# A change to a kernel

A Trainium2 kernel in Tile for eight cores. Each change is traced through the code before it is run; then its result is given, and at the end why.

## The inputs

From the reference program:

~~~python
kernel_name = 'mk_adaln_ffn_d2_seqx_r8_6ee376'
~~~

The reference program's inputs, by name, type and shape, before any split over the cores:

~~~text
x: bfloat16 [32, 128, 128]
fside_BxS_0: bfloat16 [32, 128]
cond_1024: bfloat16 [32, 128]
L0_cond_coeffs: bfloat16 [3, 3, 3]
L0_ffn_Wg: bfloat16 [128, 8]
L0_ffn_bg: bfloat16 [8]
L0_ffn_W1: bfloat16 [8, 128, 256]
L0_ffn_b1: bfloat16 [8, 256]
L0_ffn_W2: bfloat16 [8, 256, 128]
L0_ffn_b2: bfloat16 [8, 128]
L1_cond_Wx: bfloat16 [128, 128]
L1_cond_Wh: bfloat16 [128, 128]
L1_cond_b: bfloat16 [128]
L1_ffn_ln_scale: bfloat16 [128]
L1_ffn_ln_bias: bfloat16 [128]
L1_ffn_gate_w: bfloat16 [8, 128]
L1_ffn_Wg: bfloat16 [8, 128, 256]
L1_ffn_Wu: bfloat16 [8, 128, 256]
L1_ffn_Wd: bfloat16 [8, 256, 128]
L1_ffn_sWg: bfloat16 [128, 256]
L1_ffn_sWu: bfloat16 [128, 256]
L1_ffn_sWd: bfloat16 [256, 128]
~~~

## The kernel

This version passes the check below.

~~~python
import numpy as np
import ml_dtypes
from concourse import mybir
F32 = mybir.dt.float32
BF = mybir.dt.bfloat16
FP16 = mybir.dt.float16
AF = mybir.ActivationFunctionType
OP = mybir.AluOpType
AX = mybir.AxisListType
E = 8
D = 128
NB = 32
W = 2 * NB
SWEEPS = 5
TOL = 2.0 ** -9
POOL_E = (4, 5)
def input_shard_spec():
    b = ("core_a", "core_b", "hbm")
    return {
        "x": (b, None, None),
        "fside_BxS_0": (b, None),
        "cond_1024": (b, None),
    }
def _bc(ap, n):
    return ap.unsqueeze(len(ap.shape)).to_broadcast(list(ap.shape) + [n])
def _top2_gates(nc, pool, pre, lg, inv_t, eps, gt, w):
    v = nc.vector
    t3 = lambda n: pool.tile([128, 2, E], F32, name=pre + n)
    t2 = lambda n: pool.tile([128, 2], F32, name=pre + n)
    z, s2, rd = t2("z"), t2("s2"), t2("rd")
    mx, d, th, sel, den, ex, es = (t3(n) for n in "mx d th sel den ex es".split())
    for r in range(2):
        v.max(out=mx[:, r, :], in_=lg[:, r, :])
    yield
    w.tensor_tensor(d[:], lg, _bc(mx[:, :, 0], E), OP.subtract)
    yield
    v.tensor_tensor(sel[:], lg, _bc(mx[:, :, 1], E), OP.is_ge)
    yield
    nc.scalar.activation(th[:], d[:], AF.Tanh, scale=0.5 * inv_t)
    yield
    v.tensor_scalar(den[:], th[:], -1.0, 1.0, OP.mult, OP.add)
    yield
    v.reciprocal(den[:], den[:])
    w.tensor_scalar(ex[:], th[:], 1.0, None, OP.add)
    yield
    w.tensor_tensor(ex[:], ex[:], den[:], OP.mult)
    yield
    w.tensor_tensor(es[:], ex[:], sel[:], OP.mult)
    yield
    v.tensor_reduce(z[:], ex[:], AX.X, OP.add)
    v.tensor_reduce(s2[:], es[:], AX.X, OP.add)
    yield
    v.scalar_tensor_tensor(rd[:], z[:], float(eps), s2[:], OP.mult, OP.add)
    yield
    v.reciprocal(rd[:], rd[:])
    yield
    w.tensor_tensor(gt, es[:], _bc(rd[:], E), OP.mult)
    yield
def kernel(tc, ins, outs):
    nc = tc.nc
    out = outs[0]
    v, s, pe, g = nc.vector, nc.scalar, nc.tensor, nc.gpsimd
    const_np = np.zeros((128, 152), ml_dtypes.bfloat16)
    const_np[:, :128] = np.eye(128)
    mask_np = np.zeros((128, 12), np.float32)
    for n in range(4):
        for a in range(3):
            for b in range(3):
                r = n * 9 + a * 3 + b
                mask_np[r, 0:4] = (a >= 1, a == 0, a == 2, a != 2)
                mask_np[r, 4:8] = (b >= 1, b == 0, b == 2, b != 2)
                mask_np[r, 8 + n] = 1
    const_np[:, 128:152] = mask_np.view(ml_dtypes.bfloat16)
    const_d = nc.inline_tensor(const_np, "constbf")
    with tc.sbuf_pool(name="const", bufs=1) as cp, tc.sbuf_pool(name="work", bufs=1) as wp, \
            tc.sbuf_pool(name="rot", bufs=3) as rp, tc.psum_pool(name="ps", bufs=1) as pp:
        def bank(i, shape=(128, 512), dt=F32, name="bk"):
            return pp.tile(list(shape), dt, name=name, tag=f"k{i}", bufs=1)
        s.preload_act_table(AF.Gelu)
        f, c = ins["fside_BxS_0"], ins["cond_1024"]
        FC = [cp.tile([36, 128], BF, name=f"FC{i}") for i in range(2)]
        nc.sync.dma_start(out=FC[1][:], in_=c[:, :].unsqueeze(1).to_broadcast([4, 9, 128]))
        CT = cp.tile([128, 152], BF, name="CT")
        nc.scalar.dma_start(out=CT[:], in_=const_d[:])
        nc.sync.dma_start(out=FC[0][:], in_=f[:, :].unsqueeze(1).to_broadcast([4, 9, 128]))
        I = CT[:, 0:128]
        mk = CT[0:36, 128:152].bitcast(F32)
        cf = cp.tile([36, 3], BF, name="cf")
        nc.gpsimd.dma_start(
            out=cf[:], in_=ins["L0_cond_coeffs"][:, :, :].rearrange("a b c -> (a b) c").unsqueeze(0).to_broadcast([4, 9, 3])
        )
        X = [cp.tile([128, 2, D], BF, name=f"X{h}") for h in range(2)]
        xv_ = [ins["x"][2 * h:2 * h + 2, :, :].flatten().rearrange("(p r d) -> p r d", p=128, r=2) for h in range(2)]
        Wx = cp.tile([128, 128], BF, name="Wx")
        Wh = cp.tile([128, 128], BF, name="Wh")
        nc.scalar.dma_start(out=X[0][:], in_=xv_[0])
        nc.scalar.dma_start(out=Wx[:], in_=ins["L1_cond_Wx"][:, :])
        dz = cp.tile([128, 512], BF, name="dz")
        v.memset(dz[:], 0.0)
        bpad = cp.tile([128, 128], BF, name="bpad")
        v.memset(bpad[:], 0.0)
        bgp = cp.tile([128, 2, E], BF, name="bgp")
        v.memset(bgp[:], 0.0)
        nc.gpsimd.dma_start(out=bpad[0:1, :], in_=ins["L1_cond_b"][:].unsqueeze(0))
        nc.gpsimd.dma_start(out=X[1][:], in_=xv_[1])
        W1 = cp.tile([128, E, 256], BF, name="W1")
        W2 = cp.tile([128, E, 2, D], BF, name="W2")
        w1v = ins["L0_ffn_W1"][:, :, :].rearrange("e d h -> d e h")
        w2v = ins["L0_ffn_W2"][:, :, :].rearrange("e (p c) d -> p e c d", c=2)
        b1r = cp.tile([8, 256], BF, name="b1r")
        b2r = cp.tile([8, D], BF, name="b2r")
        nc.sync.dma_start(out=Wh[:], in_=ins["L1_cond_Wh"][:, :])
        nc.sync.dma_start(out=W1[:, 0:4, :], in_=w1v[:, 0:4, :])
        nc.sync.dma_start(out=b1r[:], in_=ins["L0_ffn_b1"][:, :])
        nc.sync.dma_start(out=W2[:, 0:4], in_=w2v[:, 0:4])
        nc.sync.dma_start(out=W1[:, 4:8, :], in_=w1v[:, 4:8, :])
        nc.sync.dma_start(out=W2[:, 4:8], in_=w2v[:, 4:8])
        nc.sync.dma_start(out=b2r[:], in_=ins["L0_ffn_b2"][:, :])
        Wg0 = cp.tile([128, E], BF, name="Wg0")
        nc.gpsimd.dma_start(out=Wg0[:], in_=ins["L0_ffn_Wg"][:, :])
        nc.gpsimd.dma_start(out=bgp[0:1, :, :], in_=ins["L0_ffn_bg"][:].unsqueeze(0).to_broadcast([2, E]).unsqueeze(0))
        hc4 = cp.tile([4, 128], BF, name="hc4")
        nc.gpsimd.dma_start(out=hc4[:], in_=c[:, :])
        gwr = cp.tile([8, 128], BF, name="gwr")
        nc.gpsimd.dma_start(out=gwr[:], in_=ins["L1_ffn_gate_w"][:, :])
        lnr = cp.tile([2, 128], BF, name="lnr")
        nc.gpsimd.dma_start(out=lnr[0:1, :], in_=ins["L1_ffn_ln_scale"][:].unsqueeze(0))
        nc.gpsimd.dma_start(out=lnr[1:2, :], in_=ins["L1_ffn_ln_bias"][:].unsqueeze(0))
        Wg = cp.tile([128, 9, 256], BF, name="Wg")
        Wu = cp.tile([128, 9, 256], BF, name="Wu")
        Wd = cp.tile([128, 9, 2, D], BF, name="Wd")
        nc.gpsimd.dma_start(out=Wg[:, 8, :], in_=ins["L1_ffn_sWg"][:, :])
        nc.gpsimd.dma_start(out=Wu[:, 8, :], in_=ins["L1_ffn_sWu"][:, :])
        nc.gpsimd.dma_start(out=Wd[:, 8], in_=ins["L1_ffn_sWd"][:, :].rearrange("(p c) d -> p c d", c=2))
        nc.gpsimd.dma_start(out=Wg[:, 0:8, :], in_=ins["L1_ffn_Wg"][:, :, :].rearrange("e d h -> d e h"))
        nc.gpsimd.dma_start(out=Wu[:, 0:8, :], in_=ins["L1_ffn_Wu"][:, :, :].rearrange("e d h -> d e h"))
        nc.gpsimd.dma_start(out=Wd[:, 0:8], in_=ins["L1_ffn_Wd"][:, :, :].rearrange("e (p c) d -> p e c d", c=2))
        e0 = cp.tile([128, 128], BF, name="e0")
        v.memset(e0[:], 0.0)
        v.memset(e0[0:1, :], 1.0)
        ones16 = cp.tile([128, 256], BF, name="ones16")
        v.memset(ones16[:], 1.0)
        one1 = cp.tile([128, 1], F32, name="one1")
        v.memset(one1[:], 1.0 / 128)
        mh = cp.tile([128, 2], F32, name="mh")
        g.memset(mh[:], -0.5)
        m128 = cp.tile([128, 128], F32, name="m128")
        g.memset(m128[:], 1.0 / 128)
        F36 = cp.tile([36, 3, 128], BF, name="F36")
        G36 = cp.tile([36, 2, 256], BF, name="G36")
        b1T = cp.tile([128, 2, 8], F32, name="b1T")
        h0T = cp.tile([128, 4], FP16, name="h0T")
        class Half:
            pass
        a, b = Half(), Half()
        for h, z in enumerate((a, b)):
            z.h = h
            z.xT = cp.tile([128, 256], BF, name=f"xT{h}")
            z.dW = cp.tile([128, 256], BF, name=f"dW{h}")
            z.gt0 = cp.tile([128, 2, E], F32, name=f"gtA{h}")
            z.gt1 = cp.tile([128, 2, E], F32, name=f"gtB{h}")
            z.yT = cp.tile([128, 256], BF, name=f"yT{h}")
            z.xp = cp.tile([128, 256], FP16, name=f"xp{h}")
            z.H = cp.tile([128, 256], FP16, name=f"H{h}")
            z.ends = [cp.tile([128, 2, NB + 1], FP16, name=f"end{h}{i}") for i in range(2)]
            z.mine = cp.tile([128, 2, D], BF, name=f"mine{h}")
            z.oes = {}
        y1 = [wp.tile([36, 128], BF, name=f"y1{i}") for i in range(2)]
        y2 = [wp.tile([36, 128], BF, name=f"y2{i}") for i in range(2)]
        def warm(n, k=0):
            wz = bank(k, name="wz")
            for _ in range(n):
                pe.matmul(wz[:], dz[:, 0:128], dz[:], start=True, stop=True)
        def powers():
            s.activation(y1[0][:], FC[0][:], AF.Identity, scale=mk[:, 0:1], bias=mk[:, 1:2])
            s.activation(y2[0][:], FC[0][:], AF.Identity, scale=mk[:, 2:3], bias=mk[:, 3:4])
            v.tensor_scalar(y1[1][:], FC[1][:], mk[:, 4:5], mk[:, 5:6], OP.mult, OP.add)
            v.tensor_scalar(y2[1][:], FC[1][:], mk[:, 6:7], mk[:, 7:8], OP.mult, OP.add)
            gtab(0)
            gtab(1)
            for i in (2, 1, 0):
                v.scalar_tensor_tensor(F36[:, i, :], y1[0][:], cf[:, i:i + 1], y2[0][:], OP.mult, OP.mult)
        def gtab(n):
            gv = G36[:, n // 2].rearrange("p (c n q) -> p n c q", c=2, n=2)[:, n % 2]
            v.scalar_tensor_tensor(gv, y1[1][:].rearrange("p (q c) -> p c q", c=2), mk[:, 8 + n:9 + n],
                                   y2[1][:].rearrange("p (q c) -> p c q", c=2), OP.mult, OP.mult)
        def transp(z):
            wps = bank((1, 4)[z.h], (128, 256), BF, name="wps")
            for r in range(2):
                pe.transpose(wps[:, r * 128:(r + 1) * 128], X[z.h][:, r, :], I)
            s.copy(z.xT[:], wps[:])
        def cond(z):
            h = z.h
            P01 = bank(6, (128, 2, 256), name="P01")
            P2 = bank(5, (128, 256), name="P2")
            for i in (2, 1, 0):
                pe.matmul(P2[:] if i == 2 else P01[:, i, :], F36[:, i, :], G36[:, h, :], start=True, stop=True)
            yield
            ta = wp.tile([128, 256], F32, name=f"ta{h}")
            v.tensor_tensor(ta[:], z.xT[:], P2[:], OP.mult)
            yield
            v.tensor_tensor(ta[:], ta[:], P01[:, 1, :], OP.add)
            yield
            v.tensor_tensor(ta[:], ta[:], z.xT[:], OP.mult)
            yield
            v.tensor_tensor(z.dW[:], ta[:], P01[:, 0, :], OP.add)
            yield
        def router0(z):
            h = z.h
            lp = bank(7, (128, 2, E), name="lp")
            pe.matmul(lp[:].rearrange("p r e -> p (r e)"), e0[:], bgp[:].rearrange("p r e -> p (r e)"), start=True,
                      stop=False, skip_group_check=True)
            for r in range(2):
                pe.matmul(lp[:, r, :], z.dW[:, r * 128:(r + 1) * 128], Wg0[:], start=False, stop=r == 1,
                          skip_group_check=True)
            lg = wp.tile([128, 2, E], F32, name=f"lg{h}")
            v.tensor_copy(lg[:], lp[:])
            yield
            yield from _top2_gates(nc, wp, f"a{h}", lg[:], 1.0 / 5.0, 1e-9, z.gt0[:], v)
            z.gb = wp.tile([128, 2, E], BF, name=f"gb0{h}")
            v.tensor_copy(z.gb[:], z.gt0[:])
            yield
        def gates_t(z):
            gTp = bank(5 if z.h == 0 else 2, (8, 256), name="gTp")
            for r in range(2):
                pe.matmul(gTp[:, r * 128:(r + 1) * 128], z.gb[:, r, :], I, start=True, stop=True)
            z.gT = wp.tile([8, 256], BF, name=f"gT{z.h}")
            v.tensor_copy(z.gT[:], gTp[:])
        def up0(z, e):
            z.u[e] = bank(e % 2, (128, 2, 256), name="u")
            z.hh[e] = rp.tile([128, 2, 256], BF, name="h0", tag="h0")
            for cc in range(2):
                pe.matmul(z.u[e][:, cc, :], W1[:, e, cc::2], z.dW[:], start=True, stop=True)
        def gelu0(z, e, cc):
            s.activation(z.hh[e][:, cc, :], z.u[e][:, cc, :], AF.Gelu, bias=b1T[:, cc, e:e + 1])
        def down0(z, e):
            if e >= 6:
                z.oe[e] = bank(((3, 4), (4, 0))[z.h][e - 6], (128, 2, D), name="oe")
                dst = z.oe[e]
            else:
                if e % 2 == 0:
                    z.oe[e] = bank(((3, 4, 2), (3, 4, 3))[z.h][e // 2], (128, 2, 2, D), name="oe")
                dst = z.oe[e - e % 2][:, e % 2]
            hh = z.hh.pop(e)
            for r in range(2):
                for cc in range(2):
                    pe.matmul(dst[:, r, :], hh[:, cc, r * 128:(r + 1) * 128], W2[:, e, cc, :],
                              start=cc == 0, stop=cc == 1)
        def prod0(z, e):
            n = 1 if e >= 6 else 2
            z.pr[e] = rp.tile([128, n, 2, D], BF, name="pr", tag="pr")
            gv_ = z.gt0[:, :, e:e + n].rearrange("p r e -> p e r")
            src = z.oe.pop(e)[:]
            v.tensor_tensor(z.pr[e][:], src.unsqueeze(1) if n == 1 else src, _bc(gv_, D), OP.mult)
        def accum0(z, e):
            if z.yp is None:
                z.yp = bank(7, (128, 256), name="yp")
            pr = z.pr.pop(e)
            for k in range(1 if e >= 6 else 2):
                for r in range(2):
                    pe.matmul(z.yp[:, r * 128:(r + 1) * 128], pr[:, k, r, :], I, start=e + k + r == 0, stop=False,
                              skip_group_check=True)
        def experts0(z):
            z.yp, z.u, z.hh, z.oe, z.pr = None, {}, {}, {}, {}
            up0(z, 0)
            yield
            prods = ({3: (0,), 4: (2,), 6: (4,)}, {4: (0,), 5: (2,), 6: (4,)})[z.h]
            for e in range(E):
                gelu0(z, e, 0)
                if e + 1 < E:
                    up0(z, e + 1)
                if e == (6, 7)[z.h]:
                    gates_t(z)
                if e == 6:
                    accum0(z, 0)
                if e == 7:
                    down0(z, 6)
                    prod0(z, 6)
                    accum0(z, 2)
                yield
                gelu0(z, e, 1)
                z.u.pop(e)
                if 0 < e < 7:
                    down0(z, e - 1)
                for p in prods.get(e, ()):
                    prod0(z, p)
                if e == 7:
                    down0(z, 7)
                    prod0(z, 7)
                yield
        def tail0(z):
            accum0(z, 4)
            yield
            pe.matmul(z.yp[:], b2r[:], z.gT[:], start=False, stop=False, skip_group_check=True)
            accum0(z, 6)
            yield
            accum0(z, 7)
            yv, pv = classes(z.yT[:]), classes(z.yp[:])
            for ch in range(2):
                v.tensor_copy(yv[:, ch], pv[:, ch])
            z.ps = sweep_bank(z, False, 5 if z.h == 0 else 2)
            yield
            for ch in range(2):
                pe.matmul(z.ps[:, 2 * ch:2 * ch + 2], Wx[:], yv[:, ch], start=False, stop=False, skip_group_check=True)
            yield
            xp = bank(6 if z.h == 0 else 1, (128, 256), name="xp")
            pe.matmul(xp[:], Wx[:], z.xT[:], start=True, stop=False)
            pe.matmul(xp[:], bpad[:], ones16[:], start=False, stop=False)
            pe.matmul(xp[:], Wx[:], z.yT[:], start=False, stop=True)
            v.tensor_scalar(z.xp[:], xp[:], 60000.0, -60000.0, OP.min, OP.max)
            yield
        def classes(ap):
            return ap.rearrange("p (c n q ch) -> p ch c n q", c=2, n=2, ch=2)
        def sweep_bank(z, stop, k):
            ps = bank(k, (128, 8, 2, NB), name="step")
            xv = classes(z.xT[:])
            for ch in range(2):
                pe.matmul(ps[:, 2 * ch:2 * ch + 2], Wx[:], xv[:, ch], start=ch == 0, stop=False, skip_group_check=True)
            pe.matmul(ps[:, 0:4], bpad[:], ones16[:], start=False, stop=stop, skip_group_check=True)
            return ps
        def cls(ap, k):
            return ap.rearrange("p (c n q ch) -> p c ch n q", c=2, n=2, ch=2)[:, k % 2, k // 2]
        def steps(z, ps, prev, last, end, mid=None):
            for k in range(4):
                if prev is not None:
                    pe.matmul(ps[:, k], Wh[:], prev, start=False, stop=True, skip_group_check=True)
                if last:
                    dst = cls(z.H[:], k)
                elif k == 3:
                    dst = end[:, :, 1:1 + NB]
                else:
                    st = rp.tile([128, 2, NB], FP16, name="st", tag=f"st{z.h}")
                    dst = st[:]
                s.activation(dst, ps[:, k], AF.Tanh)
                prev = dst
                if k == 2 and mid:
                    mid()
                yield
        def guess(z):
            yield from steps(z, sweep_bank(z, True, 2 + z.h), None, False, z.ends[1])
        def fill(z, k):
            ps = bank(k, (128, 8, 2, NB), name="step")
            xv = classes(z.xp[:])
            for ch in range(2):
                pe.matmul(ps[:, 2 * ch:2 * ch + 2], I, xv[:, ch], start=ch == 0, stop=False, skip_group_check=True)
            return ps
        def rnn(z):
            def mid():
                z.nps = fill(z, (6, 5)[w % 2])
            for w in range(SWEEPS):
                yield from steps(z, z.ps, z.ends[(w + 1) % 2][:, :, 0:NB], w == SWEEPS - 1, z.ends[w % 2],
                                 mid if w < SWEEPS - 1 else None)
                z.ps = z.nps
        def verify(zs):
            d = wp.tile([128, 2, 2, NB - 1], F32, name="vd")
            for z in zs:
                v.tensor_tensor(d[:, z.h], cls(z.H[:], 3)[:, :, 0:NB - 1], z.ends[SWEEPS % 2][:, :, 1:NB], OP.subtract)
                yield
            cn = wp.tile([128, 1], F32, name="vc")
            v.tensor_reduce(cn[:], d[:].rearrange("p h n q -> p (h n q)"), AX.X, OP.max, apply_absolute_value=True)
            v.tensor_scalar(cn[:], cn[:], TOL, None, OP.is_le)
            yield
            vp = bank(7, (1, 1), name="vp")
            pe.matmul(vp[:], cn[:], m128[:, 0:1], start=True, stop=True)
            bad = wp.tile([1, 1], mybir.dt.int32, name="bad")
            v.tensor_scalar(bad[:], vp[:], 1.0, None, OP.is_lt)
            a.flag = nc.values_load(bad[:], skip_runtime_bounds_check_because="only compared with 0")
            yield
        def redo(zs):
            with tc.If(a.flag != 0):
                for z in zs:
                    st = z.ends[SWEEPS % 2]
                    with tc.For_i(0, NB, 1):
                        ps = fill(z, 7)
                        prev = st[:, :, 0:NB]
                        for k in range(4):
                            pe.matmul(ps[:, k], Wh[:], prev, start=False, stop=True, skip_group_check=True)
                            prev = cls(z.H[:], k)
                            s.activation(prev, ps[:, k], AF.Tanh)
                        v.tensor_copy(st[:, :, 1:1 + NB], prev)
                    drain(router1(z, 7, v))
                    sa = wp.tile([128, 2, D], F32, name=f"fa{z.h}")
                    yb = bank(7, (128, 2, D), name="fy")
                    for r in range(2):
                        pe.matmul(yb[:, r, :], z.yT[:, r * 128:(r + 1) * 128], I, start=True, stop=True)
                    v.tensor_copy(sa[:], yb[:])
                    fg = wp.tile([128, 2, 256], BF, name=f"fg{z.h}")
                    ft = wp.tile([128, 2, 256], BF, name=f"ft{z.h}")
                    for e in range(9 - z.h):
                        gp = bank(7, (128, 2, 256), name="fgp")
                        for cc in range(2):
                            pe.matmul(gp[:, cc, :], Wg[:, e, cc::2], z.H[:], start=True, stop=True)
                        s.activation(fg[:], gp[:], AF.Silu)
                        up = bank(7, (128, 2, 256), name="fup")
                        for cc in range(2):
                            pe.matmul(up[:, cc, :], Wu[:, e, cc::2], z.H[:], start=True, stop=True)
                        v.tensor_tensor(ft[:], fg[:], up[:], OP.mult)
                        po = bank(7, (128, 2, D), name="fo")
                        for r in range(2):
                            for cc in range(2):
                                pe.matmul(po[:, r, :], ft[:, cc, r * 128:(r + 1) * 128], Wd[:, e, cc, :],
                                          start=cc == 0, stop=cc == 1)
                        for r in range(2):
                            if e == 8:
                                v.tensor_tensor(sa[:, r, :], sa[:, r, :], po[:, r, :], OP.add)
                            else:
                                v.scalar_tensor_tensor(sa[:, r, :], po[:, r, :], z.gt1[:, r, e:e + 1], sa[:, r, :],
                                                       OP.mult, OP.add)
                    if z.h == 0:
                        v.tensor_tensor(z.mine[:], sa[:], X[0][:], OP.add)
                        continue
                    hi, lo = fg[:, 0, :], fg[:, 1, :]
                    sv = sa[:].rearrange("p r d -> p (r d)")
                    v.tensor_copy(hi, sv)
                    v.tensor_tensor(lo, sv, hi, OP.subtract)
                    accf = z.acc[:].rearrange("p r d -> p (r d)")
                    pe.matmul(accf, I, hi, start=True, stop=False, skip_group_check=True)
                    pe.matmul(accf, I, lo, start=False, stop=False, skip_group_check=True)
                    v.memset(z.gt1[:], 0.0)
                    for p in z.pend:
                        v.memset(p[:], 0.0)
        def consts1():
            cps = bank(2, name="cps")
            gwp, lnp = cps[:, 0:8], cps[:, 8:10]
            pe.matmul(gwp, gwr[:], I[0:8, 0:8], start=True, stop=True)
            pe.matmul(lnp, lnr[:], I[0:2, 0:2], start=True, stop=True)
            gw = cp.tile([128, 8], F32, name="gw")
            v.tensor_copy(gw[:], gwp)
            ln = cp.tile([128, 2], F32, name="ln")
            v.tensor_copy(ln[:], lnp)
            gs = cp.tile([128, 8], F32, name="gs")
            v.tensor_scalar(gs[:], gw[:], ln[:, 0:1], None, OP.mult)
            lnb = cp.tile([128, 128], F32, name="lnb")
            v.tensor_copy(lnb[:], ln[:, 1:2].to_broadcast([128, 128]))
            yield
            cps = bank(3, name="cps")
            mean_p, cb_p = cps[:, 16:24], cps[:, 24:32]
            pe.matmul(mean_p, m128[:], gs[:], start=True, stop=True)
            pe.matmul(cb_p, lnb[:], gw[:], start=True, stop=True)
            gc = cp.tile([128, 8], F32, name="gc")
            v.tensor_tensor(gc[:], gs[:], mean_p, OP.subtract)
            v.tensor_copy(Rt[:, 0:8], gc[:])
            v.tensor_tensor(Rt[:, 9:17], gc[:], Rt[:, 0:8], OP.subtract)
            v.memset(Rt[:, 8:9], 1.0 / 128)
            v.tensor_copy(cb[:], cb_p)
            yield
        Rt = cp.tile([128, 17], BF, name="Rt")
        cb = cp.tile([128, 8], F32, name="cb")
        def router1(z, k, w):
            h = z.h
            hsq = wp.tile([128, 256], F32, name=f"hsq{h}")
            v.tensor_tensor(hsq[:], z.H[:], z.H[:], OP.mult)
            yield
            rl = bank(k, (128, 2, 10), name="rl")
            for r in range(2):
                cs = slice(r * 128, (r + 1) * 128)
                pe.matmul(rl[:, r, 0:9], z.H[:, cs], Rt[:, 0:9], start=r == 0, stop=False, skip_group_check=True)
                pe.matmul(rl[:, r, 0:8], z.H[:, cs], Rt[:, 9:17], start=False, stop=False, skip_group_check=True)
                pe.matmul(rl[:, r, 9:10], hsq[:, cs], one1[:], start=False, stop=r == 1, skip_group_check=True)
            yield
            rs = wp.tile([128, 2, 10], F32, name=f"rs{h}")
            s.copy(rs[:], rl[:])
            var = wp.tile([128, 2], F32, name=f"var{h}")
            w.tensor_tensor(var[:], rs[:, :, 8], rs[:, :, 8], OP.mult)
            yield
            w.tensor_tensor(var[:], rs[:, :, 9], var[:], OP.subtract)
            yield
            w.tensor_scalar(var[:], var[:], 1e-5, None, OP.add)
            yield
            g.tensor_tensor(var[:], var[:], mh[:], OP.pow)
            yield
            lg = wp.tile([128, 2, E], F32, name=f"lgb{h}")
            w.tensor_tensor(lg[:], rs[:, :, 0:8], _bc(var[:], E), OP.mult)
            yield
            w.tensor_tensor(lg[:], lg[:], cb[:].unsqueeze(1).to_broadcast([128, 2, E]), OP.add)
            yield
            yield from _top2_gates(nc, wp, f"b{h}", lg[:], 1.0, 1e-5, z.gt1[:], g)
        ORDERS = [[8] + list(range(8)), list(range(8)) + [8]]
        def g1(z, i):
            z.gp[i] = bank(((0, 2), (5, 0))[z.h][i % 2], (128, 2, 256), name="gp")
            for cc in range(2):
                pe.matmul(z.gp[i][:, cc, :], Wg[:, ORDERS[z.h][i], cc::2], z.H[:], start=True, stop=True)
        def u1(z, i):
            z.up[i] = bank((1, 3)[(i + z.h) % 2], (128, 2, 256), name="up")
            for cc in range(2):
                pe.matmul(z.up[i][:, cc, :], Wu[:, ORDERS[z.h][i], cc::2], z.H[:], start=True, stop=True)
        def experts1(z, rt):
            nxt = lambda n: [next(rt, None) for _ in range(n)]
            oe, ts, wait, pend = None, {}, [], []
            z.pend = pend
            z.gp, z.up, z.acc = {}, {}, None
            ORDER = ORDERS[z.h]
            n = len(ORDER)
            def acc():
                if z.acc is None:
                    z.acc = bank(7 if z.h == 0 else 6, (128, 2, D), name="acc")
                    for r in range(2):
                        pe.matmul(z.acc[:, r, :], z.yT[:, r * 128:(r + 1) * 128], I, start=r == 0, stop=False,
                                  skip_group_check=True)
                return z.acc
            def accum(last=False):
                p = pend.pop(0)
                accf = acc()[:].rearrange("p r d -> p (r d)")
                for k in range(2):
                    pe.matmul(accf, I, p[:, k].rearrange("p r d -> p (r d)"), start=False, stop=last and k == 1,
                              skip_group_check=True)
            def prods():
                while wait:
                    pe_, po = wait.pop(0)
                    p = rp.tile([128, 2, 2, D], BF, name="pr1", tag="pr")
                    gv_ = z.gt1[:, :, pe_ - 1:pe_ + 1].rearrange("p r e -> p e r")
                    v.tensor_tensor(p[:], po[:], _bc(gv_, D), OP.mult)
                    pend.append(p)
            def down(j):
                nonlocal oe
                e, t = ORDER[j], ts.pop(j)
                if e == 8:
                    for r in range(2):
                        for cc in range(2):
                            pe.matmul(acc()[:, r, :], t[:, cc, r * 128:(r + 1) * 128], Wd[:, e, cc, :],
                                      start=False, stop=j == n - 1 and r + cc == 2, skip_group_check=True)
                    return
                if e % 2 == 0:
                    oe = bank(4 if z.h == 0 else (2, 4)[e // 2 % 2], (128, 2, 2, D), name="oe1")
                for r in range(2):
                    for cc in range(2):
                        pe.matmul(oe[:, e % 2, r, :], t[:, cc, r * 128:(r + 1) * 128], Wd[:, e, cc, :],
                                  start=cc == 0, stop=cc == 1)
                if e % 2 == 1:
                    wait.append((e, oe))
            done = 0
            g1(z, 0)
            yield
            u1(z, 0)
            if z.h:
                acc()
            yield
            for i in range(n):
                e = ORDER[i]
                sg = rp.tile([128, 2, 256], BF, name="sg", tag="sg")
                ts[i] = rp.tile([128, 2, 256], BF, name="t1", tag="t1", bufs=4)
                s.activation(sg[:], z.gp.pop(i)[:], AF.Silu)
                if i + 1 < n:
                    g1(z, i + 1)
                nxt(0 if z.h else 1)
                yield
                if e in POOL_E:
                    us = rp.tile([128, 2, 256], BF, name="us", tag="us")
                    s.copy(us[:], z.up.pop(i)[:])
                    g.tensor_tensor(ts[i][:], sg[:], us[:], OP.mult)
                else:
                    v.tensor_tensor(ts[i][:], sg[:], z.up.pop(i)[:], OP.mult)
                if i + 1 < n:
                    u1(z, i + 1)
                if pend:
                    accum()
                lag = 2 if z.h == 0 or (i and ORDER[i - 1] in POOL_E) else 1
                while done <= i - lag:
                    down(done)
                    done += 1
                nxt(0 if z.h else 20 if i == 4 else 1)
                if i >= 4:
                    prods()
                yield
            if ORDER[-1] == 8:
                prods()
                while pend:
                    accum()
                while done < n:
                    down(done)
                    done += 1
            else:
                while done < n:
                    down(done)
                    done += 1
                prods()
                yield
                while pend:
                    accum(len(pend) == 1)
            v.tensor_tensor(z.mine[:], z.acc[:], X[z.h][:], OP.add)
            yield
        def ship(z):
            h = z.h
            every = cp.tile([128, 8, 256], BF, name=f"every{h}")
            with tc.collective(replica_groups=[list(range(8))], shared_outs=[every[:]], sems=1) as cc_:
                (recv,) = cc_.sems
                cc_.remote_dma_broadcast_einops(every[:], z.mine[:].rearrange("p r d -> p (r d)"), remote_sem=recv,
                                                repeat="R p f -> S p R f")
                cc_.wait_inc(recv, 16, acquire=[every[:]])
            ov = out[:, :, :].rearrange("(R h n) t d -> h R (n t d)", R=8, h=2)[h].rearrange("R (p f) -> p R f", p=128)
            nc.sync.dma_start(out=ov, in_=every[:])
        def step(gen, n=1):
            ok = True
            for _ in range(n):
                ok = next(gen, 0) is None
            return ok
        def drain(*gens):
            gens = list(gens)
            while gens:
                gens = [q for q in gens if step(q)]
        ET = mybir.EngineType
        with tc.manual_schedule(engines={ET.PE, ET.Activation, ET.DVE}):
            warm(8)
            powers()
            transp(a)
            ca, cb_, ga, gb = cond(a), cond(b), guess(a), guess(b)
            step(ca)
            step(ga)
            transp(b)
            step(ca)
            warm(1)
            gtab(2)
            step(ga)
            step(gb)
            step(ca)
            b1p = bank(1, (128, 2, 8), name="b1p")
            for cc in range(2):
                pe.matmul(b1p[:, cc, :], b1r[:, cc::2], I[0:8, 0:8], start=True, stop=True)
            warm(1)
            step(ga)
            step(gb)
            step(ca)
            warm(1)
            drain(ca)
            v.tensor_copy(b1T[:], b1p[:])
            step(ga)
            step(gb)
            warm(1)
            l0a, l0b = experts0(a), experts0(b)
            rt = router0(a)
            step(l0a, 1)
            step(rt, 1)
            step(l0a, 1)
            step(gb)
            gtab(3)
            step(rt, 2)
            h0p = bank(4, (128, 4), name="h0p")
            pe.matmul(h0p[:], hc4[:], I[0:4, 0:4], start=True, stop=True)
            v.tensor_scalar(h0T[:], h0p[:], 60000.0, -60000.0, OP.min, OP.max)
            for z in (a, b):
                for i in range(2):
                    g.tensor_copy(z.ends[i][:, :, 0:1], h0T[:, 2 * z.h:2 * z.h + 2].unsqueeze(2))
            step(l0a, 1)
            step(cb_)
            step(rt, 1)
            step(cb_)
            step(l0a, 1)
            step(rt, 3)
            step(cb_)
            step(rt, 2)
            step(l0a, 1)
            step(cb_)
            drain(rt)
            drain(cb_)
            rtb = router0(b)
            cs = consts1()
            while 7 not in a.u:
                step(l0a)
            step(l0a)
            step(l0b, 1)
            drain(l0a)
            ta, tb = tail0(a), tail0(b)
            ra, rb = rnn(a), rnn(b)
            step(ta)
            step(l0b, 1)
            step(ta, 2)
            step(l0b, 1)
            step(ta)
            step(ra)
            step(l0b, 1)
            step(ta)
            n = 0
            while step(l0b):
                step(ra)
                if n in (0, 1, 2, 3):
                    step(rtb, 4)
                if n == 6:
                    step(cs)
                n += 1
            drain(rtb)
            step(tb)
            step(ra)
            step(tb, 2)
            step(ra)
            step(tb)
            step(rb)
            step(ra)
            step(tb)
            for _ in range(2):
                step(rb)
                warm(1, 4)
                step(ra)
                warm(1, 4)
            step(cs)
            while step(ra):
                warm(1, 4)
                step(rb)
                warm(1, 4)
            ra_, rb_ = router1(a, 7, v), router1(b, 6, g)
            l1a, l1b = experts1(a, ra_), experts1(b, rb_)
            s.preload_act_table(AF.Silu)
            step(rb)
            step(ra_, 1)
            step(l1a, 1)
            warm(1, 4)
            step(ra_, 1)
            step(l1a, 1)
            step(ra_, 4)
            while step(rb):
                step(l1a)
            vf = verify((a, b))
            step(l1a)
            step(vf, 2)
            step(rb_, 2)
            step(l1a)
            step(vf)
            while step(l1a):
                step(rb_)
            drain(vf)
            step(l1b, 2)
            while step(rb_):
                pass
            step(l1b, 2)
            redo((a, b))
            ship(a)
            drain(l1b)
            ship(b)
~~~

## The check

Each version is built for the chip and then run in the instruction-level simulator with its race detector on. The run must end, and the outputs must be finite and agree with the reference within bounds. A version can fail by a data race, a semaphore race, a deadlock, NaN or inf, wrong values, a read of memory that it has not written, or a refusal by the build. The simulator fills memory that was never written with NaN and refuses most reads of bytes that still belong to an earlier tile. Tile gives a tile its slot at its first write; tiles of one tag take their slots in the order in which the code first writes them, while other ready work may be reordered; a deadlock over slots is found when the kernel is built.

## Change 1, to the kernel above

~~~diff
--- before.py
+++ after.py
@@ -13,7 +13,7 @@
 W = 2 * NB
 SWEEPS = 5
 TOL = 2.0 ** -9
-POOL_E = (4, 5)
+POOL_E = ((), (4, 5))
 def input_shard_spec():
     b = ("core_a", "core_b", "hbm")
     return {
@@ -279,6 +279,8 @@
                     accum0(z, 2)
                 yield
                 gelu0(z, e, 1)
+                if e == 7 and z.h:
+                    yield
                 z.u.pop(e)
                 if 0 < e < 7:
                     down0(z, e - 1)
@@ -360,7 +362,7 @@
             v.tensor_reduce(cn[:], d[:].rearrange("p h n q -> p (h n q)"), AX.X, OP.max, apply_absolute_value=True)
             v.tensor_scalar(cn[:], cn[:], TOL, None, OP.is_le)
             yield
-            vp = bank(7, (1, 1), name="vp")
+            vp = bank(2, (1, 1), name="vp")
             pe.matmul(vp[:], cn[:], m128[:, 0:1], start=True, stop=True)
             bad = wp.tile([1, 1], mybir.dt.int32, name="bad")
             v.tensor_scalar(bad[:], vp[:], 1.0, None, OP.is_lt)
@@ -474,7 +476,7 @@
             yield
             w.tensor_tensor(lg[:], lg[:], cb[:].unsqueeze(1).to_broadcast([128, 2, E]), OP.add)
             yield
-            yield from _top2_gates(nc, wp, f"b{h}", lg[:], 1.0, 1e-5, z.gt1[:], g)
+            yield from _top2_gates(nc, wp, f"b{h}", lg[:], 1.0, 1e-5, z.gt1[:], w)
         ORDERS = [[8] + list(range(8)), list(range(8)) + [8]]
         def g1(z, i):
             z.gp[i] = bank(((0, 2), (5, 0))[z.h][i % 2], (128, 2, 256), name="gp")
@@ -542,9 +544,9 @@
                 s.activation(sg[:], z.gp.pop(i)[:], AF.Silu)
                 if i + 1 < n:
                     g1(z, i + 1)
-                nxt(0 if z.h else 1)
-                yield
-                if e in POOL_E:
+                nxt(2 if 0 < i < 5 and not z.h else 0)
+                yield
+                if e in POOL_E[z.h]:
                     us = rp.tile([128, 2, 256], BF, name="us", tag="us")
                     s.copy(us[:], z.up.pop(i)[:])
                     g.tensor_tensor(ts[i][:], sg[:], us[:], OP.mult)
@@ -554,11 +556,11 @@
                     u1(z, i + 1)
                 if pend:
                     accum()
-                lag = 2 if z.h == 0 or (i and ORDER[i - 1] in POOL_E) else 1
+                lag = 2 if z.h == 0 or (i and ORDER[i - 1] in POOL_E[z.h]) else 1
                 while done <= i - lag:
                     down(done)
                     done += 1
-                nxt(0 if z.h else 20 if i == 4 else 1)
+                nxt(0 if z.h else 20 if i == 4 else 2)
                 if i >= 4:
                     prods()
                 yield
@@ -573,10 +575,12 @@
                 while done < n:
                     down(done)
                     done += 1
+                yield
                 prods()
                 yield
                 while pend:
                     accum(len(pend) == 1)
+                yield
             v.tensor_tensor(z.mine[:], z.acc[:], X[z.h][:], OP.add)
             yield
         def ship(z):
@@ -680,7 +684,9 @@
             drain(rtb)
             step(tb)
             step(ra)
-            step(tb, 2)
+            step(tb)
+            step(ra)
+            step(tb)
             step(ra)
             step(tb)
             step(rb)
@@ -696,7 +702,7 @@
                 warm(1, 4)
                 step(rb)
                 warm(1, 4)
-            ra_, rb_ = router1(a, 7, v), router1(b, 6, g)
+            ra_, rb_ = router1(a, 7, v), router1(b, 6, v)
             l1a, l1b = experts1(a, ra_), experts1(b, rb_)
             s.preload_act_table(AF.Silu)
             step(rb)
@@ -706,20 +712,21 @@
             step(ra_, 1)
             step(l1a, 1)
             step(ra_, 4)
+            n = 2
             while step(rb):
                 step(l1a)
+                n += 1
             vf = verify((a, b))
-            step(l1a)
-            step(vf, 2)
-            step(rb_, 2)
-            step(l1a)
-            step(vf)
+            while n < 19:
+                step(vf)
+                step(rb_)
+                step(l1a)
+                n += 1
             while step(l1a):
-                step(rb_)
-            drain(vf)
-            step(l1b, 2)
-            while step(rb_):
-                pass
+                step(l1b)
+                step(vf)
+                step(rb_, 2)
+            drain(vf, rb_)
             step(l1b, 2)
             redo((a, b))
             ship(a)
~~~

### Trace

**Step 1. The hunks in order.**
- `POOL_E = ((), (4, 5))`: indexed by half; half a sends no product to the Pool engine.
- `experts0`: one extra `yield` for half b after the second gelu of e=7.
- `verify`: `vp` moves from tag k7 to k2.
- `router1`: the gates get `w` instead of `g`.
- `experts1`: new `nxt` counts (first half 2 for 0<i<5, second half 20 or 2), `POOL_E[z.h]` twice, two extra yields in the tail of half a.
- Main: one `step(tb, 2)` split around a `step(ra)`; router b takes `v`; a counter `n` up to 19; half b's experts start while half a's end; `drain(vf, rb_)`.

**Step 2. Recount of `l0b`, `ra`, `rb`.** `experts0(b)` had 1+16 = 17 yields and now has 18. Four are taken before `while step(l0b)`, so the loop runs 14 times. `ra` had 1 step and reaches 15. The three `step(ra)` between the `tb` steps give 18, the one after `step(rb)` gives 19, and the two-trip loop gives 20 and then an exhausted call. `rnn` has 5*4 = 20 yields, so H of half a is complete. `while step(ra)` then fails at once, since `next(gen, 0)` returns 0. `rb` is at 3, and `step(rb)` makes 4.

**Step 3. Do the shifted sweeps collide on banks 5, 6 or 2?** `fill(z, (6, 5)[w % 2])` runs at k==2. For half a that is ra 3, 7, 11, 15, on banks 6, 5, 6, 5. At ra 15 bank 5 is refilled; its old contents were last read at ra 12. Half b fills bank 6 at rb 3, after ra 16 last read it, and bank 5 at rb 7, after ra 20. Half b's first bank 2 is read through rb 4; the next bank 2 user is `g1(a,1)` in l1a step 3, after rb 5. No tile is read after its successor's first write.

**Step 4. The new yield at e=7.** Between `gelu0(z,7,1)` and `down0(z,7)` only ra 14 runs. `down0(7)` writes bank 0, whose `u[6]` was already read by gelu. `prod0(7)` takes a third-rotation "pr" slot, that of pr2, which `accum0(z, 2)` consumed at l0b step 16. `gates_t(b)` at step 16 (n=11) needs `z.gb`: router b has 14 yields, and n = 0..3 gives 16 steps. Satisfied.

**Step 5. Tail b.** Its steps keep their order: `z.ps` gets its last Wx matmuls in step 4, before the first `step(rb)`, and `z.xp` comes in step 5, before rb 3 fills from it. That split changes only where ra falls.

**Step 6. Does half a's gate exist when `prods` reads it?** `router1` yields 8 times plus 12 in `_top2_gates`, 20 in all. Six steps precede. i=0 adds 2 (8), i=1 adds 4 (12), i=2 (16), i=3 (20), and i=4 adds 22 more calls. `if i >= 4: prods()` therefore follows the write of `z.gt1`. Bank 7: `rl` is copied at ra_ step 3, inside `step(ra_, 4)`; `acc` is first written at i=2. The order holds.

**Step 7. Count of l1a.** 2 + 18 + 4 = 24 yields. Two come first, then `while step(rb)` succeeds for rb 5..20, 16 times, so n=18. The `n < 19` loop runs once: vf 1, rb_ 1, l1a 19 (first half of i=8). The final loop has five bodies, for l1a 20..24, and so gives l1b 5 steps, vf 4 more, and rb_ 10 more.

**Step 8. Is bank 6 safe with so few rb_ steps?** `rl` of half b and half b's `acc` share k6. Body 1: l1b 1 is `g1(b,0)` on bank 5, whose sweep tile was last read at rb 20; then rb_ steps 2 and 3 write `rl` and perform `s.copy(rs[:], rl[:])`. Body 2: l1b 2 writes `acc` on bank 6. The copy precedes it in code order by one body. Tight, but closed by the line `step(rb_, 2)`.

**Step 9. Remaining banks in the overlap.** Body 2 also writes `u1(b,0)` on bank 3; half a's i=7 up-product was read at l1a 18. Body 3 does silu and `g1(b,1)` on bank 0, whose half a tile i=8 was read at l1a 19. Body 4 writes `u1(b,1)` on bank 1, read for half a at l1a 20. Half a's bank 4: e6 and e7 come at l1a 21, and prods reads them at 22; half b's bank 4 starts only with e=2. Half a's `acc` stays on bank 7 until l1a 24.

**Step 10. `vp` on bank 2.** vf 4 falls in body 3. Half a's last bank 2 tile is i=7, read at l1a 17. Half b's first `oe` on bank 2 is `down(0)` in l1b step 6, after the drain; `bad` has read `vp` by then. Staying on bank 7 would have cut into half a's live `acc`, so the move fits. `values_load` waits for `bad` on DVE, whose matmul and `cn` stand earlier in code; no cycle.

**Step 11. The redo block with seven l1b steps done.** At that point half b has `down(0)` in `oe` and gp/up tiles from old H, and `z.pend` is empty since prods begin at i=4. If the branch runs, it zeroes `z.gt1`, so later products of experts 0..7 vanish, while expert 8, last in `ORDERS[1]`, is computed afterwards from new H; `range(9 - z.h)` agrees. `z.acc` exists from l1b 2, and `rb_` is drained before, so `gt1` is not overwritten later. Half a's `mine` is written at l1a 24, before redo rewrites it. Bank 7 is free then.

**Step 12. Moved operations.** DVE now does the small float32 SBUF arithmetic of router b and the gates; add, subtract, mult and compare with broadcast inputs from partition 0 are legal, and no two SBUF inputs start in different quadrants, the case the Trainium skill's VectorE page warns of. `pow` stays on `g`. Half a's products read `up` as their only PSUM input, within the limit of one PSUM tensor input on the skill's PSUM page.

**Step 13. Slots.** "t1" has 4 buffers: half a's last tile is consumed at l1a 21, half b's first is written at body 4. "pr" holds at most e5 and e7 of half a, both accumulated at l1a 23; the last has `stop`. "sg" is consumed one half-trip after its write.

**Step 14. Weighing.** No fault was found. The riskiest new access is half b's `acc` on bank 6 right after `rl`, closed by `step(rb_, 2)` in the first body of the final loop. The forecast is that the version will pass.

Verdict before the run: it passes the check (chance of passing: 87 in 100).

### Result

The version passed the check.

## Why change 1 passed

A near version deadlocked:

~~~text
concourse.bass_interp.DeadlockException: Deadlock detected!
Tile vp_1009 (needed by I-1010, InstMatmult from kernel.py::366) is waiting for a slot of tag 'k7' of pool 'ps' (bufs=1); all of that tag's slots are held by acc_827.
If the tiles on a line above must be live at the same time, raise bufs= for their tag or give some of them another tag.
Core 0, ins I-1012, InstTensorScalarPtr from kernel.py::368 deadlocked waiting for instruction I-1010, InstMatmult from kernel.py::366 to complete in instruction I-1012
Core 0, ins I-1014, InstTensorLoad from kernel.py::369 deadlocked waiting for instruction I-1012, InstTensorScalarPtr from kernel.py::368 to complete in instruction I-1014
[cut]
~~~

From that version to this one:

~~~diff
--- before.py
+++ after.py
@@ -363,5 +363,5 @@
             v.tensor_scalar(cn[:], cn[:], TOL, None, OP.is_le)
             yield
-            vp = bank(7, (1, 1), name="vp")
+            vp = bank(2, (1, 1), name="vp")
             pe.matmul(vp[:], cn[:], m128[:, 0:1], start=True, stop=True)
             bad = wp.tile([1, 1], mybir.dt.int32, name="bad")
~~~

The weak point is `vp`. `verify` yields after each half's difference and after `cn`, so its matmul comes in the fourth step. One step runs in `while n < 19`, so the fourth falls in the third body of `while step(l1a)`, beside l1a step 22.

Half a's `acc`, a tile of tag `k7`, is first written at i=2. Its last matmuls come at l1a 23 and `z.mine` reads it at 24. The earlier kernel kept `vp` on bank 7 safely because `drain(vf)` stood after its `while step(l1a)`.

The near version differs only in `bank(7, (1, 1), name="vp")`. Its message says `vp_1009` waits for a slot of `k7` held by `acc_827`. PE is in `manual_schedule`, so `acc`'s closing matmuls likely stand behind the `vp` matmul that waits for `acc` to be released. The message's remaining edges are cut.

`vp = bank(2, (1, 1), name="vp")` removes the wait. Half a's last bank 2 tile, i=7, is read at l1a 17, and half b's first `oe1` there comes at l1b 6, after `drain(vf, rb_)`. The deciding rule, that one slot cannot hold two live tiles, comes from the message and `bufs=1`.

On a chip. No chip run of this version is shown, and a pass in the simulator leaves that open.

The trace in hindsight. The forecast was right. Step 10 decided it: it placed `vp` on bank 2 between l1a 17 and l1b 6 and saw that bank 7 still held half a's live `acc`. It said "cut into", without naming the result: a slot wait that deadlocks, as the near version shows.

Step 7 is false in "vf 4 more": the five bodies call `vf` five times, but only three yields remain (steps 2, 3 and 4); the other calls find it exhausted. Its l1a, l1b and `rb_` counts hold on recount, as do steps 2, 4, 6 and 8.

The pass settles the simulator's view of the bank 6 handover in step 8. Whether the redo branch of step 11 was taken is not shown.

To carry over. When generators are interleaved under a manual schedule, recount which step first writes each tile of a one-buffer tag, and check that no use of the previous holder, on any engine, stands later in code order.
